# A change to a kernel

A Trainium2 kernel in raw Bass. Each change is traced through the code before it is run; then its result is given, and at the end why.

## The inputs

From the reference program:

~~~python
kernel_name = 'mk_seq_postln_d1_jaxref_r8_4de9b0'
~~~

The reference program's inputs, by name, type and shape:

~~~text
L0_attn_x: float32 [8, 512, 128]
L0_attn_w_qkv: float32 [3072, 128]
L0_attn_w_out: float32 [128, 1024]
L0_attn_b_out: float32 [128]
L0_attn_ln_g: float32 [64]
L0_attn_ln_b: float32 [64]
L0_attn_w1: float32 [16, 64]
L0_attn_b1: float32 [16]
L0_attn_w2: float32 [1, 16]
L0_attn_b2: float32 [1]
L0_ffn_g1: float32 [128]
L0_ffn_Wq: float32 [128, 128]
L0_ffn_Wdkv: float32 [128, 64]
L0_ffn_Wuk: float32 [64, 128]
L0_ffn_Wuv: float32 [64, 128]
L0_ffn_Wo: float32 [128, 128]
L0_ffn_g2: float32 [128]
L0_ffn_gate_w: float32 [128, 8]
L0_ffn_w1: float32 [8, 128, 256]
L0_ffn_w2: float32 [8, 256, 128]
~~~

## The kernel

This version passes the check below. Parts that the changes do not touch are left out, as marked.

~~~python
from contextlib import ExitStack
import numpy as np
import concourse.bass as bass
from concourse import mybir
ALU = mybir.AluOpType
ACT = mybir.ActivationFunctionType
AX = mybir.AxisListType.X
F32 = mybir.dt.float32
F32R = mybir.dt.float32r
BF16 = mybir.dt.bfloat16
NEG_MAX = float(np.finfo(np.float32).min)
ds = bass.ds
B, T, D = 8, 512, 128
P = 128
C = T // P
NC = B * C
H, DH = 16, 64
INNER = H * DH
NI = INNER // P
TOPK = 32
HB = P // TOPK
NH = B // HB
GH = 16
GR0 = 32
LN_EPS = 1e-5
RMS_EPS = 1e-6
MH, MD = 16, 8
LAT = 64
NG = MH // 4
R = 32
SHIFT = 3 * MD
NE, EH = 8, 256
# ... lines 33 to 35 left out
        self.eng, self.sem, self.n, self.base = eng, sem, 0, 0
# ... lines 37 to 40 left out
def head_at(k):
    return 2 * (k % (H // 2)) + k // (H // 2)
def gated_attention(nc, keep, x, xT, wqkvT, woutT, b_out, ln_g, ln_b, w1gT, b1g, w2gT, b2g):
    X, ident, SR, delta = keep["X"], keep["ident"], keep["SR"], keep["delta"]
    ctx = ExitStack()
    with ctx:
        def sb(name, shape, dt=F32):
# ... lines 48 to 56 stand in the diff
        wmean = sb("wmean", [P, 2])
        Wc = sb("Wc", [P, DH])
        w1raw = sb("w1raw", [P, 64])
# ... lines 60 to 70 left out
        selb = sb("selb", [B, B, P])
# ... lines 72 to 98 stand in the diff
        bank = [ctx.enter_context(nc.psum_tensor(f"a{i}", [P, 512], F32)) for i in range(8)]
        ld_gate, ld_zero, ld_x, ld_w = sem("ld_gate"), sem("ld_zero"), sem("ld_x"), sem("ld_w")
        ld_xT = [sem(f"ld_xT{j}") for j in range(4)]
        ld_wq = sem("ld_wq")
        zeroed, consts = sem("zeroed"), sem("consts")
        wc_ready, cb_ps = sem("wc_ready"), sem("cb_ps")
        f_ps, f_sb, g_ps, g_used, std_ready, hpre, gelu, sc_ps = (
# ... lines 106 to 116 stand in the diff
        block = ctx.enter_context(nc.Block())
        @block.sync
        def _(sp):
            sp.dma_start(WQKV[:, 0:INNER], wqkvT[:, 0:INNER]).then_inc(ld_wq, 16)
            sp.dma_start(gcol[0:DH, :], ln_g).then_inc(ld_gate, 16)
            sp.dma_start(gcol[DH:P, :], ln_g).then_inc(ld_gate, 16)
# ... lines 123 to 142 left out
        def _(pool):
# ... lines 144 to 150 left out
            own(pool.memset(w2sel[:, :, :], 0.0))
# ... lines 152 to 158 stand in the diff
            own(pool.memset(ones64[DH:P, GR0:GR0 + GH], 1.0 / DH))
            own(pool.affine_select(out=ident[:, :], in_=ident[:, :], compare_op=ALU.not_equal, fill=1.0, base=0,
                               pattern=[[-1, P]], channel_multiplier=1))
            own(pool.affine_select(out=selb[:, :, :], in_=selb[:, :, :], compare_op=ALU.not_equal, fill=1.0, base=0,
                               pattern=[[-1, B], [0, P]], channel_multiplier=1))
            own(pool.affine_select(out=selh[:, :, :], in_=selh[:, :, :], compare_op=ALU.is_ge, fill=0.0, base=0,
                                   pattern=[[1, NH * P]], channel_multiplier=-TOPK))
            own(pool.affine_select(out=selh[:, :, :], in_=selh[:, :, :], compare_op=ALU.is_ge, fill=0.0,
                               base=TOPK - 1, pattern=[[-1, NH * P]], channel_multiplier=TOPK))
            own(pool.iota(iota32[:, :], pattern=[[1, TOPK]], base=0, channel_multiplier=0,
                      allow_small_or_imprecise_dtypes=True))
# ... lines 170 to 178 stand in the diff
            own(pool.affine_select(out=keep["identb"][:, :], in_=keep["identb"][:, :], compare_op=ALU.not_equal,
                               fill=1.0, base=0, pattern=[[-1, P]], channel_multiplier=1))
            for at in (0, T - P):
                tri = keep["maskb"][:, at:at + P]
# ... lines 183 to 199 stand in the diff
                                       base_all[:, b, :].unsqueeze(1).broadcast_to([P, C, D]), ALU.add))
        @block.tensor
        def _(pe):
            mm = nc.tensor.matmul
# ... lines 204 to 245 left out
            pe.wait_ge(ld_x, 16)
            pe.wait_ge(gr_ready, 1)
            pe.wait_ge(w1_scaled, 1)
            for b in range(B):
                o = (2 * TOPK + 1) * (b % HB)
# ... lines 251 to 319 stand in the diff
            own = Chain(act, act_own)
            for j in range(B // 2):
# ... lines 322 to 324 left out
                A(Fc[:, j % 2, :], bank[j % 2][:, :], ACT.Copy).then_inc(f_sb, 1)
# ... lines 326 to 338 left out
            A(wqkv[:, D:3 * D], bank[5][:, 0:2 * D], ACT.Identity, scale=g1c[:, :]).then_inc(w1_scaled, 1)
            own(A(wqkv[:, 0:D], wqkv[:, 0:D], ACT.Identity, scale=g1c[:, :]))
            own(A(w1raw, w1raw, ACT.Identity, scale=g2c[:, :]))
            A(keep["w1h"][:, :, :], w1raw, ACT.Copy).then_inc(w1_high, 1)
# ... lines 343 to 378 stand in the diff
            own = Chain(dve, dve_own)
# ... lines 380 to 427 left out
            V_.memset(GR[:, :, 2 * TOPK:], 1.0 / T).then_inc(gr_ready, 1)
            dve.wait_ge(sr_ps, 1)
# ... lines 430 to 536 stand in the diff
        upto = 2 * NE if e == NE - 2 else min(2 * NE, 2 * e + 3)
        units += [("hidden", k) for k in range(sum(u[0] == "hidden" for u in units), upto)] + [("down", e)]
    slots = range(UNIT_FROM, UNIT_FROM + SLOTS)
    placed = []
    for slot, (what, n) in zip(slots, units):
# ... lines 542 to 548 left out
def order_of_trip(b):
    units = expert_units()
    steps = []
# ... lines 552 to 555 left out
        for at, what, n in units:
# ... lines 557 to 559 left out
        for kc, at in enumerate(VALUE_AT):
# ... lines 561 to 567 left out
        for kc, at in enumerate(SELECT_AT):
# ... lines 569 to 572 left out
    for slot in range(SLOTS):
# ... lines 574 to 585 left out
        for after, what, k in AT.get(slot, []):
            put(what, b + after, k)
        steps += START.get((b, slot), [])
        experts(slot, ("hidden", "down"))
    return steps
# ... lines 591 to 597 stand in the diff
        def sb(name, shape, dt=F32):
            return ctx.enter_context(nc.sbuf_tensor(name, shape, dt))
# ... lines 600 to 607 stand in the diff
        qT2 = sb("qT2", [P, 2, T], F32R)
# ... lines 609 to 611 left out
        oT = sb("oT", [P, NG, T])
# ... lines 613 to 623 stand in the diff
        lg, lgx, ex = sb("lg", [P, C, NE]), sb("lgx", [P, C, NE]), sb("ex", [P, C, NE])
        before, equal = sb("before", [P, C, NE, NE]), sb("equal", [P, C, NE, NE])
# ... lines 626 to 643 stand in the diff
        trips = [order_of_trip(b) for b in range(-2, B + 2)]
        order = [step for steps in trips for step in steps]
        in_turn = [step for step in order if step[0] in IN_TURN]
        bank_of = {step: (i % BANKS, i // BANKS) for i, step in enumerate(in_turn)}
        def bank(*step):
            return turns[bank_of[step][0]]
        def is_full(*step):
            return full[bank_of[step][0]]
        def is_free(*step):
            return free[bank_of[step][0]]
        def wait_full(eng, *step):
            eng.wait_ge(is_full(*step), bank_of[step][1] + 1)
        def wait_free(eng, *step):
            eng.wait_ge(is_free(*step), bank_of[step][1] + 1)
# ... lines 658 to 663 left out
        def _(sp):
            for b in range(B):
                sp.wait_ge(s["out_ready"], b + 1)
                sp.dma_start(out_v[:, C * b:C * b + C, :], outb[:, :, :]).then_inc(s["out_done"], 16)
            sp.wait_ge(s["out_done"], 16 * B)
        @block.gpsimd
        def _(pool):
            own = Chain(pool, s["own_pool"])
# ... lines 672 to 690 stand in the diff
                    wait(pool, "pv_done", C * (NG * (b - 1) + n + 1))
                    pool.tensor_copy(va[:, :, 4 * n:4 * n + 4, 0:MD],
                                     vstage[:, b % 2, :, 4 * MD * n:4 * MD * n + 4 * MD].rearrange(
                                         "p c (h m) -> p c h m", m=MD)).then_inc(s["v_placed"], 1)
# ... lines 695 to 697 left out
                    pool.tensor_tensor(r2[:, :], me2[:, :], mhalf[:, 0:C], ALU.pow).then_inc(s["r2_ready"], 1)
# ... lines 699 to 725 left out
                    pool.tensor_tensor(rs3[:, :], ve3[:, :], mhalf[:, 0:C], ALU.pow).then_inc(s["rs3_ready"], 1)
        @block.tensor
        def _(pe):
            mm, tr = nc.tensor.matmul, nc.tensor.transpose
            for step in order:
                what, b, n = step
                if what in IN_TURN:
                    into = bank(*step)
                    if bank_of[step][1]:
                        pe.wait_ge(is_free(*step), bank_of[step][1])
# ... lines 736 to 744 stand in the diff
                    for c in range(C):
                        last = tr(into[:, P * c:P * c + P], xr[:, c, :], ident[:, :])
                    last.then_inc(is_full(*step), 1)
# ... lines 748 to 867 left out
        def _(act):
            A = nc.scalar.activation
            for what, b, n in order:
                u = NG * b + n
                if what in ("nextT", "attnT", "tokensT", "keys", "queries", "again"):
                    wait_full(act, what, b, n)
                    src = bank(what, b, n)
                if what == "normalize":
# ... lines 876 to 883 stand in the diff
                    wait_full(act, "qkv", b, n)
                    src = bank("qkv", b, n)
# ... lines 886 to 948 left out
        def _(dve):
            V = nc.vector
            own = Chain(dve, s["own_dve"])
            for what, b, n in order:
# ... lines 953 to 963 left out
                    V.tensor_tensor(xb, xb, bank("apply", b, 0)[:, :].rearrange("p (c d) -> p c d", d=D),
                                    ALU.add).then_inc(is_free("apply", b, 0), 1)
                elif what == "deviations":
# ... lines 967 to 969 left out
                    last.then_inc(s["st1_ready"], 1)
                elif what == "variances":
                    dve.wait_ge(s["st1_ready"], b + 1)
# ... lines 973 to 989 stand in the diff
                    cs, p = SCORES[i]
                    dve.wait_ge(s["s_ps"], SCORE_STEPS * u + i + 1)
# ... lines 992 to 1021 left out
                    V.tensor_copy(lg[:, :, :], bank("logits", b, 0)[:, 0:C * NE].rearrange("p (c e) -> p c e", e=NE)
                                  ).then_inc(is_free("logits", b, 0), 1)
# ... lines 1024 to 1054 left out
                elif what == "sum":
                    if n == 0:
                        dve.wait_ge(s["comb_ready"], b + 1)
                    wait(dve, "prod_used", NE * b + n - 1)
                    wait_full(dve, "down", b, n)
                    V.tensor_tensor(prod[:, n % 2, :, :], bank("down", b, n)[:, :].rearrange("p (c d) -> p c d", d=D),
                                    comb[:, :, n:n + 1].broadcast_to([P, C, D]), ALU.mult).then_inc(is_free("down", b, n), 1)
                elif what == "norm":
# ... lines 1063 to 1069 stand in the diff
                    V.tensor_scalar(ve3[:, :], mv3[:, :, 1], LN_EPS, None, ALU.add).then_inc(s["ve3_ready"], 1)
                elif what == "result":
                    dve.wait_ge(s["rs3_ready"], b + 1)
# ... lines 1073 to 1076 left out
def program(nc, ins, out):
    with ExitStack() as ctx:
        def sb(name, shape, dt=F32):
            return ctx.enter_context(nc.sbuf_tensor(name, shape, dt))
        keep = {
            "X": sb("X", [P, NC, D]),
            "qs": sb("qs", [P, 2, C, MH, R], F32R),
            "ks": sb("ks", [P, 2, C, MH, R], F32R),
            "ident": sb("ident", [P, P]),
            "identb": sb("identb", [P, P], BF16),
            "maskb": sb("maskb", [P, T], BF16),
            "tri": sb("tri", [P, NE, NE]),
            "SR": sb("SR", [P, NH, T]),
            "delta": sb("delta", [P, NH, D]),
            "va": sb("va", [P, C, MH, R]),
            "w1h": sb("w1h", [P, NE, EH], F32R),
            "w1l": sb("w1l", [P, NE, EH], F32R),
# ... lines 1094 to 1105 stand in the diff
                         (keep["g2c"][:, :], ins["g2"]), (keep["wgate"][:, :], ins["gate_w"]),
# ... lines 1107 to 1147 left out
~~~

## The check

Each version is built for the chip and then run in the instruction-level simulator with its race detector on. The run must end, and the outputs must be finite and agree with the reference within bounds. A version can fail by a data race, a semaphore race, a deadlock, NaN or inf, wrong values, a read of memory that it has not written, or a refusal by the build. The simulator fills memory that was never written with NaN and refuses most reads of bytes that still belong to an earlier tile.

## Change 1, to the kernel above

~~~diff
--- before.py
+++ after.py
@@ -48,9 +48,10 @@
             return ctx.enter_context(nc.sbuf_tensor(name, shape, dt))
         def sem(name):
             return ctx.enter_context(nc.semaphore(name))
+        idle_q, idle_k = (keep[n][:, :, :, :, :].bitcast(F32).rearrange("p a c h r -> p (a c h r)") for n in ("qs", "ks"))
         XT = sb("XT", [P, B * T])
         WQKV = sb("WQKV", [P, 3 * INNER])
-        WOUT = sb("WOUT", [P, NI, D])
+        WOUT, V1 = keep["WOUT"], keep["V1"]
         room = sb("room", [P, 8, T])
         Fc, sq, var, hid = (room[:, 2 * i:2 * i + 2, :] for i in range(4))
         wsum = sb("wsum", [P, DH])
@@ -72,27 +73,21 @@
         selh = sb("selh", [B, NH, P])
         rcol = sb("rcol", [P, 1])
         iota32 = sb("iota32", [P, TOPK])
-        scores = sb("scores", [B, T])
-        cur = sb("cur", [B, 2, T])
+        scores, gv, ones512, mask, pos, slot = (idle_q[0:B, T * i:T * i + T] for i in range(6))
+        cur = idle_q[0:B, 6 * T:8 * T].rearrange("b (i t) -> b i t", i=2)
         top8 = sb("top8", [B, 8])
-        gv = sb("gv", [B, T])
-        ones512 = sb("ones512", [B, T])
-        mask = sb("mask", [B, T])
-        pos = sb("pos", [B, T])
-        slot = sb("slot", [B, T])
         slotT = sb("slotT", [P, B, C])
         gT = sb("gT", [P, B, C])
-        GR = sb("GR", [P, NC, 2 * TOPK + 1])
+        GR = idle_k[:, 0:NC * (2 * TOPK + 1)].rearrange("p (i k) -> p i k", i=NC)
         Xg = sb("Xg", [P, B * TOPK])
         Xc = sb("Xc", [P, B * TOPK])
         xm = sb("xm", [P, B])
-        QK = XT[:, :].rearrange("p (i t) -> p i t", t=B * TOPK)
-        V = sb("V", [P, NH, INNER])
-        S0 = Fc.rearrange("p n (h t) -> p n h t", t=TOPK)
-        mx = sb("mx", [P, NH, 6, H])
-        BD = sb("BD", [P, H, P])
+        QK = [XT[:, 0:2 * NI * P].rearrange("p (i t) -> p i t", t=P), keep["QK1"]]
+        V = [sb("V0", [P, INNER]), V1]
+        S0 = room[:, 0, :].rearrange("p (h t) -> p h t", t=TOPK)
+        OT = room[:, 2:4, :].rearrange("p k (q t) -> p (k q) t", t=P)
         BDT = room[:, 4:8, :].rearrange("p k (q t) -> p (k q) t", t=P)
-        OT = sq.rearrange("p k (q t) -> p (k q) t", t=P)
+        mx = sb("mx", [P, 5, H])
         vmT = sb("vmT", [P, NI, B])
         base = sb("base", [B, D])
         base_all = sb("base_all", [P, B, D])
@@ -106,11 +101,11 @@
             sem(n) for n in ("f_ps", "f_sb", "g_ps", "g_used", "std_ready", "hpre", "gelu", "sc_ps"))
         sc_sb, sig, slot_ready, slotT_ps, slotT_sb, sr_ps, sr_sb, gr_ready = (
             sem(n) for n in ("sc_sb", "sig", "slot_ready", "slotT_ps", "slotT_sb", "sr_ps", "sr_sb", "gr_ready"))
+        qk1_sb = sem("qk1_sb")
         xs_ps, xs_sb, qk_ps, q_sb, k_sb, v_ps, v_sb, vm_ps, vm_sb, base_ps, base_sb = (
             sem(n) for n in ("xs_ps", "xs_sb", "qk_ps", "q_sb", "k_sb", "v_ps", "v_sb", "vm_ps", "vm_sb", "base_ps", "base_sb"))
-        s_ps, s_sb, s_shift, s_exp, em, bd_ready, bdT_ps, bdT_sb, o_ps, o_sb, dl_ps, dl_sb = (
-            sem(n) for n in ("s_ps", "s_sb", "s_shift", "s_exp", "em", "bd_ready", "bdT_ps", "bdT_sb", "o_ps", "o_sb",
-                             "dl_ps", "dl_sb"))
+        s_ps, m_ready, s_shift, s_exp, em, bdT_ready, o_ps, o_sb, dl_ps, all_sb = (
+            sem(n) for n in ("s_ps", "m_ready", "s_shift", "s_exp", "em", "bdT_ready", "o_ps", "o_sb", "dl_ps", "all_sb"))
         ld_next = sem("ld_next")
         wqk_ps, w1_scaled, w1_high = sem("wqk_ps"), sem("w1_scaled"), sem("w1_high")
         dve_own, pool_own, act_own = sem("dve_own"), sem("pool_own"), sem("act_own")
@@ -152,7 +147,7 @@
             own(pool.memset(selb[:, :, :], 0.0))
             own(pool.memset(selh[:, :, :], 1.0))
             own(pool.memset(ones8[:, :], 1.0))
-            own(pool.memset(ones512[:, :], 1.0))
+            own(pool.memset(ones512, 1.0))
             own(pool.memset(keep["mhalf"][:, :], -0.5))
             own(pool.memset(keep["tri"][:, :, :], 1.0))
             own(pool.memset(ones64[0:DH, 0:GH], 1.0 / DH))
@@ -170,9 +165,8 @@
             for a in range(HB):
                 own(pool.iota(rcol[TOPK * a:TOPK * (a + 1), :], pattern=[[0, 1]], base=0, channel_multiplier=1,
                           allow_small_or_imprecise_dtypes=True))
-            own(pool.affine_select(out=keep["tri"][:, :, :], in_=keep["tri"][:, :, :], compare_op=ALU.is_gt, fill=0.0,
-                               base=0, pattern=[[1, NE], [-1, NE]], channel_multiplier=0))
-            pool.memset(BD[:, :, :], 0.0).then_inc(consts, 1)
+            pool.affine_select(out=keep["tri"][:, :, :], in_=keep["tri"][:, :, :], compare_op=ALU.is_gt, fill=0.0,
+                               base=0, pattern=[[1, NE], [-1, NE]], channel_multiplier=0).then_inc(consts, 1)
             pool.wait_ge(consts, 1)
             own(pool.memset(keep["identb"][:, :], 0.0))
             own(pool.memset(keep["maskb"][:, :], 0.0))
@@ -183,17 +177,20 @@
                 own(pool.affine_select(out=tri, in_=tri, compare_op=ALU.is_ge, fill=BIG, base=0, pattern=[[-1, P]],
                                        channel_multiplier=1))
             pool.wait_ge(wc_ready, 2)
-            own(pool.memset(keep["qs"][:, :, :, :, :].bitcast(F32), 0.0))
-            own(pool.memset(keep["ks"][:, :, :, :, :].bitcast(F32), 0.0))
-            own(pool.memset(keep["ks"][:, :, :, :, SHIFT:SHIFT + 2].bitcast(F32), 1.0))
-            pool.wait_ge(gr_ready, 1)
             own(pool.memset(keep["va"][:, :, :, :], 0.0))
             own(pool.memset(keep["va"][:, :, :, MD:MD + 1], 1.0))
+            own(pool.memset(keep["BDT1"], 0.0))
+            pool.wait_ge(gr_ready, 1)
+            own(pool.memset(BDT, 0.0))
+            pool.wait_ge(sr_sb, 1)
+            own(pool.memset(keep["qs"][:, :, :, :, :].bitcast(F32), 0.0))
             pool.wait_ge(w1_high, 1)
             own(pool.tensor_tensor(keep["w1l"][:, :, :], keep["w1raw"], keep["w1h"][:, :, :].bitcast(F32),
                                    ALU.subtract))
-            pool.wait_ge(ld_x, 16)
-            pool.wait_ge(base_sb, 2)
+            pool.wait_ge(xs_ps, NH)
+            own(pool.memset(keep["ks"][:, :, :, :, :].bitcast(F32), 0.0))
+            own(pool.memset(keep["ks"][:, :, :, :, SHIFT:SHIFT + 2].bitcast(F32), 1.0))
+            pool.wait_ge(all_sb, 2)
             for b in range(B):
                 ts = slice(C * b, C * b + C)
                 own(pool.tensor_tensor(X[:, ts, :], X[:, ts, :],
@@ -251,69 +248,66 @@
                 for c in range(C):
                     last = mm(bank[4 + b // HB][:, o:o + 2 * TOPK + 1], X[:, C * b + c, :], GR[:, C * b + c, :],
                               start=(c == 0), stop=(c == C - 1))
-            last.then_inc(xs_ps, 1)
+                if b % HB == HB - 1:
+                    last.then_inc(xs_ps, 1)
+            def queries_keys(n, banks):
+                for g in range(4):
+                    for k in range(4):
+                        at = P * (4 * g + k)
+                        last = mm(banks[g][:, P * k:P * k + P], WQKV[:, at:at + P], Xg[:, P * n:P * n + P],
+                                  start=True, stop=True)
+                    last.then_inc(qk_ps, 1)
+            def values(n, banks):
+                for k in range(2):
+                    mm(banks[k][:, :], Xc[:, P * n:P * n + P],
+                       WQKV[:, 2 * INNER + 512 * k:2 * INNER + 512 * k + 512], start=True, stop=True).then_inc(v_ps, 1)
             pe.wait_ge(xs_sb, 1)
             pe.wait_ge(ld_w, 48)
             pe.wait_ge(sr_sb, 1)
-            for i in range(NI):
-                if i >= 4:
-                    pe.wait_ge(q_sb, i - 3)
-                for k in range(2):
-                    n = 2 * i + k
-                    last = mm(bank[i % 4][:, 256 * k:256 * k + 256], WQKV[:, P * n:P * n + P], Xg[:, :],
-                              start=True, stop=True)
-                last.then_inc(qk_ps, 1)
-            for n in range(NH):
-                for k in range(2):
-                    if n == 1:
-                        pe.wait_ge(v_sb, k + 1)
-                    mm(bank[6 + k][:, :], Xc[:, P * n:P * n + P],
-                       WQKV[:, 2 * INNER + 512 * k:2 * INNER + 512 * k + 512], start=True, stop=True).then_inc(v_ps, 1)
+            queries_keys(0, bank[0:4])
+            pe.wait_ge(xs_sb, 2)
             for i in range(NI):
                 last = mm(bank[4][:, B * i:B * i + B], WQKV[:, 2 * INNER + P * i:2 * INNER + P * i + P], xm[:, :],
                           start=True, stop=True)
             last.then_inc(vm_ps, 1)
+            values(0, bank[6:8])
+            pe.wait_ge(q_sb, 2)
+            pe.wait_ge(k_sb, 2)
+            for odd in range(2):
+                rows = slice(DH * odd, DH * odd + DH)
+                for i in range(NI):
+                    for a in range(HB):
+                        at = slice(TOPK * a, TOPK * a + TOPK)
+                        last = mm(bank[odd][at, TOPK * i:TOPK * i + TOPK], QK[0][rows, i, at], QK[0][rows, NI + i, at],
+                                  start=True, stop=True, tile_position=(DH * odd, TOPK * a))
+                last.then_inc(s_ps, 1)
             pe.wait_ge(vm_sb, 1)
             for i in range(NI):
                 mm(bank[5][0:B, 0:D], vmT[:, i, :], WOUT[:, i, :], start=(i == 0), stop=False)
             mm(bank[5][0:B, 0:D], ones8[:, :], bout[:, :], start=False, stop=True).then_inc(base_ps, 1)
+            pe.wait_ge(v_sb, 2)
+            queries_keys(1, [bank[k] for k in (2, 3, 6, 7)])
             pe.wait_ge(base_sb, 1)
             for b in range(B):
                 last = mm(bank[4 + b // 4][:, D * (b % 4):D * (b % 4) + D], selb[:, b, :], base[:, :],
                           start=True, stop=True)
             last.then_inc(base_ps, 1)
-            pe.wait_ge(q_sb, NI // 2)
-            pe.wait_ge(k_sb, NI // 2)
-            pe.wait_ge(v_sb, 4)
-            pe.wait_ge(base_sb, 2)
-            for n in range(NH):
-                for q in range(4):
-                    for k in range(4):
-                        h = head_at(4 * q + k)
-                        rows = slice(DH * (h % 2), DH * (h % 2) + DH)
-                        last = mm(bank[4 * n + q][:, P * k:P * k + P], QK[rows, h // 2, P * n:P * n + P],
-                                  QK[rows, NI + h // 2, P * n:P * n + P], start=True, stop=True)
-                last.then_inc(s_ps, 1)
-            for n in range(NH):
-                pe.wait_ge(bd_ready, n + 1)
-                for q in range(4):
-                    for k in range(4):
-                        last = nc.tensor.transpose(bank[4 * n + q][:, P * k:P * k + P], BD[:, 4 * q + k, :],
-                                                   ident[:, :])
-                    last.then_inc(bdT_ps, 1)
-                pe.wait_ge(bdT_sb, 4 * n + 4)
-                for k in range(H):
-                    h = head_at(k)
-                    i = h // 2
-                    rows = slice(DH * (h % 2), DH * (h % 2) + DH)
-                    last = mm(bank[4 * n + i // 4][rows, P * (i % 4):P * (i % 4) + P], V[:, n, DH * h:DH * h + DH],
-                              BDT[:, k, :], start=True, stop=True)
-                last.then_inc(o_ps, 1)
-                pe.wait_ge(o_sb, 2 * n + 2)
-                for i in range(NI):
-                    last = mm(bank[4 * n + 2][:, 0:D], OT[:, i, :], WOUT[:, i, :], start=(i == 0),
-                              stop=(i == NI - 1))
-                last.then_inc(dl_ps, 1)
+            pe.wait_ge(qk1_sb, 2)
+            values(1, bank[2:4])
+            pe.wait_ge(bdT_ready, 1)
+            pe.wait_ge(all_sb, 2)
+            for k in range(H):
+                h = head_at(k)
+                i = h // 2
+                rows = slice(DH * (h % 2), DH * (h % 2) + DH)
+                last = mm(bank[4 + i // 4][rows, P * (i % 4):P * (i % 4) + P], V[0][:, DH * h:DH * h + DH],
+                          BDT[:, k, :], start=True, stop=True)
+            last.then_inc(o_ps, 1)
+            pe.wait_ge(o_sb, 2)
+            pe.wait_ge(qk1_sb, 4)
+            for i in range(NI):
+                last = mm(bank[6][:, 0:D], OT[:, i, :], WOUT[:, i, :], start=(i == 0), stop=(i == NI - 1))
+            last.then_inc(dl_ps, 1)
         @block.scalar
         def _(act):
             A = nc.scalar.activation
@@ -343,36 +337,36 @@
             A(wqkv[:, 0:D], wqkv[:, 0:D], ACT.Copy, scale=MD ** -0.5)
             A(wgate[:, :], wgate[:, :], ACT.Identity, scale=g2c[:, :])
             A(wexp2[:, :, :, :], wexp2[:, :, :, :], ACT.Copy, scale=0.5)
-            act.wait_ge(xs_ps, 1)
-            for i in range(NI // 2, NI):
-                act.wait_ge(qk_ps, i + 1)
-                A(QK[:, 2 * i:2 * i + 2, :], bank[i % 4][:, :].rearrange("p (k t) -> p k t", k=2),
+            for g in range(2, 4):
+                act.wait_ge(qk_ps, g + 1)
+                A(QK[0][:, 4 * g:4 * g + 4, :], bank[g][:, :].rearrange("p (k t) -> p k t", k=4),
                   ACT.Copy).then_inc(k_sb, 1)
-            for n in range(NH):
-                for k in range(2):
-                    act.wait_ge(v_ps, 2 * n + k + 1)
-                    A(V[:, n, 512 * k:512 * k + 512], bank[6 + k][:, :], ACT.Copy).then_inc(v_sb, 1)
-            def exponentials(n):
-                act.wait_ge(s_shift, 2 * n + 1)
-                A(mx[:, n, 1, :], mx[:, n, 0, :], ACT.Exp, scale=-1.0).then_inc(em, 1)
-                act.wait_ge(s_shift, 2 * n + 2)
-                A(S0[:, n, :, :], S0[:, n, :, :], ACT.Exp).then_inc(s_exp, 1)
-            exponentials(0)
-            for n in range(NH):
-                for q in range(4):
-                    act.wait_ge(bdT_ps, 4 * n + q + 1)
-                    if n and q == 0:
-                        act.wait_ge(o_ps, 1)
-                    A(BDT[:, 4 * q:4 * q + 4, :], bank[4 * n + q][:, :].rearrange("p (k t) -> p k t", k=4),
-                      ACT.Copy).then_inc(bdT_sb, 1)
-                if n == 0:
-                    exponentials(1)
-                act.wait_ge(o_ps, n + 1)
-                if n:
-                    act.wait_ge(dl_ps, 1)
-                for i in range(2):
-                    A(OT[:, 4 * i:4 * i + 4, :], bank[4 * n + i][:, :].rearrange("p (k t) -> p k t", k=4),
-                      ACT.Copy).then_inc(o_sb, 1)
+            for k in range(2):
+                act.wait_ge(v_ps, k + 1)
+                A(V[0][:, 512 * k:512 * k + 512], bank[6 + k][:, :], ACT.Copy).then_inc(v_sb, 1)
+            def other_half(g, of):
+                act.wait_ge(qk_ps, 4 + g + 1)
+                A(QK[1][:, 4 * g:4 * g + 4, :], of[:, :].rearrange("p (k t) -> p k t", k=4), ACT.Copy,
+                  scale=DH ** -0.5 if g < 2 else 1.0).then_inc(qk1_sb, 1)
+            act.wait_ge(m_ready, 1)
+            A(mx[:, 1, :], mx[:, 0, :], ACT.Exp, scale=-1.0).then_inc(em, 1)
+            act.wait_ge(s_shift, 1)
+            A(S0, S0, ACT.Exp).then_inc(s_exp, 1)
+            other_half(0, bank[2])
+            other_half(1, bank[3])
+            other_half(2, bank[6])
+            act.wait_ge(base_ps, 2)
+            for n in range(2):
+                A(base_all[:, 4 * n:4 * n + 4, :], bank[4 + n][:, :].rearrange("p (b d) -> p b d", b=4),
+                  ACT.Copy).then_inc(all_sb, 1)
+            other_half(3, bank[7])
+            for k in range(2):
+                act.wait_ge(v_ps, 2 + k + 1)
+                A(V[1][:, 512 * k:512 * k + 512], bank[2 + k][:, :], ACT.Copy).then_inc(v_sb, 1)
+            act.wait_ge(o_ps, 1)
+            for i in range(2):
+                A(OT[:, 4 * i:4 * i + 4, :], bank[4 + i][:, :].rearrange("p (k t) -> p k t", k=4),
+                  ACT.Copy).then_inc(o_sb, 1)
         @block.vector
         def _(dve):
             V_ = nc.vector
@@ -430,107 +424,106 @@
             for n in range(NH):
                 last = V_.tensor_scalar(SR[:, n, :], bank[2 + n][:, :], rcol[:, :], None, ALU.is_equal)
             last.then_inc(sr_sb, 1)
-            dve.wait_ge(xs_ps, 1)
             for n in range(NH):
+                dve.wait_ge(xs_ps, n + 1)
                 v = bank[4 + n][:, 0:HB * (2 * TOPK + 1)].rearrange("p (b k) -> p b k", b=HB)
                 o = slice(P * n, P * n + P)
                 V_.tensor_copy(Xg[:, o].rearrange("p (b k) -> p b k", b=HB), v[:, :, 0:TOPK])
                 V_.tensor_copy(Xc[:, o].rearrange("p (b k) -> p b k", b=HB), v[:, :, TOPK:2 * TOPK])
-                last = V_.tensor_copy(xm[:, HB * n:HB * n + HB], v[:, :, 2 * TOPK])
-            last.then_inc(xs_sb, 1)
-            for i in range(NI // 2):
-                dve.wait_ge(qk_ps, i + 1)
-                V_.tensor_scalar(QK[:, 2 * i:2 * i + 2, :], bank[i % 4][:, :].rearrange("p (k t) -> p k t", k=2),
+                V_.tensor_copy(xm[:, HB * n:HB * n + HB], v[:, :, 2 * TOPK]).then_inc(xs_sb, 1)
+            for g in range(2):
+                dve.wait_ge(qk_ps, g + 1)
+                V_.tensor_scalar(QK[0][:, 4 * g:4 * g + 4, :], bank[g][:, :].rearrange("p (k t) -> p k t", k=4),
                                  DH ** -0.5, None, ALU.mult).then_inc(q_sb, 1)
             dve.wait_ge(vm_ps, 1)
             V_.tensor_copy(vmT[:, :, :], bank[4][:, 0:NI * B].rearrange("p (i b) -> p i b", b=B)).then_inc(vm_sb, 1)
+            m, e_, total, r, u = (mx[:, k, :] for k in range(5))
+            for odd in range(2):
+                heads = slice(NI * odd, NI * odd + NI)
+                src = bank[odd][:, 0:NI * TOPK].rearrange("p (k t) -> p k t", t=TOPK)
+                dve.wait_ge(s_ps, odd + 1)
+                last = V_.tensor_reduce(m[:, heads], src, AX, ALU.max)
+            own(last)
+            V_.tensor_scalar(m, m, 0.0, None, ALU.max).then_inc(m_ready, 1)
+            dve.wait_ge(m_ready, 1)
+            for odd in range(2):
+                heads = slice(NI * odd, NI * odd + NI)
+                src = bank[odd][:, 0:NI * TOPK].rearrange("p (k t) -> p k t", t=TOPK)
+                last = V_.tensor_tensor(S0[:, heads, :], src, m[:, heads].unsqueeze(2).broadcast_to([P, NI, TOPK]),
+                                        ALU.subtract)
+            last.then_inc(s_shift, 1)
             dve.wait_ge(base_ps, 1)
             V_.tensor_copy(base[:, :], bank[5][0:B, 0:D]).then_inc(base_sb, 1)
-            dve.wait_ge(base_ps, 2)
-            for n in range(2):
-                last = V_.tensor_copy(base_all[:, 4 * n:4 * n + 4, :],
-                                      bank[4 + n][:, :].rearrange("p (b d) -> p b d", b=4))
-            last.then_inc(base_sb, 1)
-            for n in range(NH):
-                m, e_, s, r, u, _ = (mx[:, n, k, :] for k in range(6))
-                dve.wait_ge(s_ps, n + 1)
-                for q in range(4):
-                    for a in range(HB):
-                        rows = slice(TOPK * a, TOPK * a + TOPK)
-                        last = V_.tensor_copy(S0[rows, n, 4 * q:4 * q + 4, :],
-                                              bank[4 * n + q][rows, :].rearrange("p (k t) -> p k t", k=4)[:, :, rows])
-                own(last)
-                own(V_.tensor_reduce(m, S0[:, n, :, :], AX, ALU.max))
-                V_.tensor_scalar(m, m, 0.0, None, ALU.max).then_inc(s_shift, 1)
-                dve.wait_ge(s_shift, 2 * n + 1)
-                V_.tensor_tensor(S0[:, n, :, :], S0[:, n, :, :], m.unsqueeze(2).broadcast_to([P, H, TOPK]),
-                                 ALU.subtract).then_inc(s_shift, 1)
-                dve.wait_ge(em, n + 1)
-                dve.wait_ge(s_exp, n + 1)
-                own(V_.tensor_reduce(s, S0[:, n, :, :], AX, ALU.add))
-                own(V_.scalar_tensor_tensor(out=s, in0=e_, scalar=float(T - TOPK), in1=s, op0=ALU.mult, op1=ALU.add))
-                own(V_.reciprocal(r, s))
-                V_.tensor_tensor(u, e_, r, ALU.mult)
-                own(V_.tensor_tensor(S0[:, n, :, :], S0[:, n, :, :], r.unsqueeze(2).broadcast_to([P, H, TOPK]),
-                                     ALU.mult))
-                if n:
-                    dve.wait_ge(bdT_ps, 4)
-                for a in range(HB):
-                    rows = slice(TOPK * a, TOPK * a + TOPK)
-                    last = V_.tensor_tensor(BD[rows, :, rows], S0[rows, n, :, :],
-                                            u[rows].unsqueeze(2).broadcast_to([TOPK, H, TOPK]), ALU.subtract)
-                last.then_inc(bd_ready, 1)
-            for n in range(NH):
-                dve.wait_ge(dl_ps, n + 1)
-                V_.tensor_copy(delta[:, n, :], bank[4 * n + 2][:, 0:D]).then_inc(dl_sb, 1)
+            dve.wait_ge(em, 1)
+            dve.wait_ge(s_exp, 1)
+            own(V_.tensor_reduce(total, S0, AX, ALU.add))
+            V_.tensor_tensor(S0, S0, e_.unsqueeze(2).broadcast_to([P, H, TOPK]), ALU.subtract)
+            own(V_.scalar_tensor_tensor(out=total, in0=e_, scalar=float(T - TOPK), in1=total, op0=ALU.mult,
+                                        op1=ALU.add))
+            own(V_.reciprocal(r, total))
+            own(V_.tensor_tensor(S0, S0, r.unsqueeze(2).broadcast_to([P, H, TOPK]), ALU.mult))
+            for a in range(HB):
+                rows = slice(TOPK * a, TOPK * a + TOPK)
+                last = V_.transpose(BDT[rows, :, rows], S0[rows, :, :])
+            last.then_inc(bdT_ready, 1)
+            dve.wait_ge(dl_ps, 1)
+            V_.tensor_copy(delta[:, 0, :], bank[6][:, 0:D])
 SCORES = [(cs, p) for cs in ((0, 1), (2,), (3,)) for p in (0, 1)]
 WEIGHTS = [(kcs, p) for kcs in ((0,), (1,), (2, 3)) for p in (1, 0)]
 SCORE_STEPS, WEIGHT_STEPS = len(SCORES), len(WEIGHTS)
 SLOTS = NG * WEIGHT_STEPS
-AHEAD = 9
+AHEAD = 12
 HALF = T // 2
 SELECT_AT = (2, 4, 6, 6)
 VALUE_AT = (3, 5, 6, 7)
 ADD_LAG = 2
 UNIT_FROM = 12
-IN_TURN = ("apply", "turn", "attnT", "project", "tokensT", "logits", "again", "keys", "queries", "nextT", "qkv", "hidden",
+IN_TURN = ("apply", "half scores", "half outputs", "half delta", "turn", "attnT", "project", "tokensT", "logits", "again", "keys", "queries", "nextT", "qkv", "hidden",
            "down")
 BANKS = 3
 AT = {
+    0: [(0, "shift", 1)],
+    1: [(0, "again", 1)],
     2: [(-1, "turn", 0)],
-    3: [(-1, "turn", 1), (0, "values", 3), (0, "shift", 1)],
-    4: [(-1, "turn", 2), (0, "again", 1)],
-    5: [(-1, "turn", 3)],
-    6: [(-1, "attnT", 0)],
-    7: [(-1, "project", 0), (-1, "statistics", 0), (0, "keys", 3)],
-    8: [(-1, "moments", 0), (-1, "root", 0), (0, "queries", 3)],
-    9: [(1, "values", 0), (-1, "scale", 0), (-1, "residuals", 0), (0, "shift", 2)],
-    10: [(-1, "tokensT", 0), (-1, "split", 0), (0, "again", 2)],
+    3: [(-1, "turn", 1), (0, "values", 3)],
+    4: [(-1, "turn", 2), (0, "keys", 3)],
+    5: [(-1, "turn", 3), (0, "queries", 3)],
+    6: [(-1, "attnT", 0), (0, "shift", 2)],
+    7: [(-1, "project", 0), (-1, "statistics", 0), (0, "again", 2)],
+    8: [(-1, "moments", 0), (-1, "root", 0)],
+    9: [(1, "values", 0), (-1, "scale", 0), (-1, "residuals", 0), (1, "keys", 0)],
+    10: [(-1, "tokensT", 0), (-1, "split", 0), (1, "queries", 0)],
     11: [(-1, "logits", 0), (-1, "rank", 0)],
-    12: [(-1, "compare", 0), (1, "keys", 0)],
-    13: [(-1, "count", 0), (-1, "combine", 0), (1, "queries", 0), (2, "next", 0)],
+    12: [(0, "shift", 3), (-1, "compare", 0)],
+    13: [(0, "again", 3), (-1, "count", 0), (-1, "combine", 0), (2, "next", 0)],
     14: [(-2, "norm", 0), (-2, "norm root", 0)],
-    15: [(1, "values", 1), (2, "nextT", 0), (-2, "result", 0), (0, "shift", 3)],
-    16: [(0, "again", 3)],
-    18: [(2, "qkv", 0), (2, "parts", 0)],
-    19: [(1, "keys", 1), (2, "qkv", 1), (2, "parts", 1)],
-    20: [(1, "queries", 1), (2, "qkv", 2), (2, "parts", 2)],
-    21: [(1, "values", 2), (2, "qkv", 3), (2, "parts", 3), (1, "shift", 0)],
-    22: [(1, "again", 0)],
+    15: [(1, "values", 1), (2, "nextT", 0), (-2, "result", 0)],
+    16: [(1, "keys", 1)],
+    17: [(1, "queries", 1)],
+    18: [(1, "shift", 0), (2, "qkv", 0), (2, "parts", 0)],
+    19: [(1, "again", 0), (2, "qkv", 1), (2, "parts", 1)],
+    20: [(2, "qkv", 2), (2, "parts", 2)],
+    21: [(1, "values", 2), (2, "qkv", 3), (2, "parts", 3)],
+    22: [(1, "keys", 2)],
+    23: [(1, "queries", 2)],
 }
-AT[1] = [(0, "keys", 2)]
-AT[2].append((0, "queries", 2))
 START = {}
 LATER = {2: (0, 1), 3: (0, 12), 4: (1, 1), 5: (2, 1), 6: (3, 1), 7: (4, 1)}
+OTHER_HALF = {(0, 4): [("half scores", 0)], (0, 5): [("half scores", 1)], (0, 6): [("half exponentials", 0)],
+              (0, 7): [("half sums", 0)], (0, 8): [("half weights", 0)], (0, 9): [("half turned", 0)],
+              (0, 10): [("half turned", 1)], (0, 16): [("half outputs", 0)], (0, 17): [("half outputs", 1)],
+              (0, 18): [("half delta", 0)]}
 def layer_norm(b, apply, deviations, variances, offset):
     for at, steps in ((apply, ["apply"]), (deviations, ["deviations"]), (variances, ["variances", "first root"]),
-                      (offset, ["offset", "normalize", "scale root"])):
+                      (offset, ["offset", "normalize"])):
         START.setdefault(at, []).extend((what, b, 0) for what in steps)
 layer_norm(0, (-2, 8), (-2, 8), (-2, 8), (-2, 10))
 layer_norm(1, (-2, 9), (-2, 9), (-2, 9), (-1, 11))
 for b in range(2, B):
     trip, slot = LATER[b]
     layer_norm(b, *((trip, slot + i) for i in range(4)))
+for at, steps in OTHER_HALF.items():
+    START.setdefault(at, []).extend((what, 0, n) for what, n in steps)
 def expert_units():
     units = []
     for e in range(NE):
@@ -591,7 +584,8 @@
 def causal_attention_and_experts(nc, keep, out):
     X, ident, identb, maskb = keep["X"], keep["ident"], keep["identb"], keep["maskb"]
     qs, ks, mhalf, tri, SR, delta = (keep[n] for n in ("qs", "ks", "mhalf", "tri", "SR", "delta"))
-    wqkv, wo, va, hid = (keep[n] for n in ("wqkv", "wo", "va", "hid"))
+    wqkv, wo, va, late = (keep[n] for n in ("wqkv", "wo", "va", "late"))
+    WOUT, QK1, V1, S1, BDT1, OT1 = (keep[n] for n in ("WOUT", "QK1", "V1", "S1", "BDT1", "OT1"))
     w1h, w1l, wexp2, wgate = (keep[n] for n in ("w1h", "w1l", "wexp2", "wgate"))
     ctx = ExitStack()
     with ctx:
@@ -600,8 +594,8 @@
         def sem(name):
             return ctx.enter_context(nc.semaphore(name))
         st1, mv1 = sb("st1", [P, C, 6]), sb("mv1", [P, 2, C, 2])
-        ve1, rs1, off1 = sb("ve1", [P, 2, C]), sb("rs1", [P, 2, C]), sb("off1", [P, 2, C])
-        sq1, me1, r1 = sb("sq1", [P, 2, C]), sb("me1", [P, 2, C]), sb("r1", [P, 2, C])
+        ve1, rs1 = sb("ve1", [P, 2, 2, C]), sb("rs1", [P, 2, 2, C])
+        rv1, off1 = sb("rv1", [P, 2, C]), sb("off1", [P, 2, C])
         xr = sb("xr", [P, C, D])
         xrT = sb("xrT", [P, T])
         qT = sb("qT", [P, 2, T], F32R)
@@ -613,11 +607,15 @@
         rden = sb("rden", [P, C, MH])
         attn = sb("attn", [P, C, D])
         attnT = sb("attnT", [P, T])
-        x2 = sb("x2", [P, C, D])
-        prod = sb("prod", [P, 2, C, D])
-        t = sb("t", [P, C, D])
-        tT = sb("tT", [P, T])
-        junk, ms2, r2 = sb("junk", [P, C, D]), sb("ms2", [P, C]), sb("r2", [P, C])
+        hid = late[:, 0:4, :].rearrange("p (a k) t -> p a k t", a=2)
+        tanh = late[:, 4:6, :]
+        prod = late[:, 6:8, :].rearrange("p a (c d) -> p a c d", d=D)
+        junk = late[:, 8, :].rearrange("p (c d) -> p c d", d=D)
+        acc = late[:, 9:11, :].rearrange("p a (c d) -> p a c d", d=D)
+        x2, t, outb = (late[:, k, :].rearrange("p (c d) -> p c d", d=D) for k in (11, 12, 14))
+        tT = late[:, 13, :]
+        mh = sb("mh", [P, 5, H])
+        ms2, r2 = sb("ms2", [P, C]), sb("r2", [P, C])
         me2 = sb("me2", [P, C])
         st3, mv3, ve3, rs3 = sb("st3", [P, C, 6]), sb("mv3", [P, C, 2]), sb("ve3", [P, C]), sb("rs3", [P, C])
         off3 = sb("off3", [P, C])
@@ -626,18 +624,15 @@
         rank, top1 = sb("rank", [P, C, NE]), sb("top1", [P, C])
         wsum, wrec = sb("wsum2", [P, C]), sb("wrec", [P, C])
         comb = sb("comb", [P, C, NE])
-        tanh = sb("tanh", [P, 2, T])
         vstage = sb("vstage", [P, 2, C, D])
         tTh, tTl = sb("tTh", [P, T], F32R), sb("tTl", [P, T], F32R)
-        acc = sb("acc", [P, 2, C, D])
-        outb = sb("outb", [P, C, D])
         psS = ctx.enter_context(nc.psum_tensor("psS", [P, 2, 512], F32))
         psW = ctx.enter_context(nc.psum_tensor("psW", [P, 2, 512], F32))
         psV = ctx.enter_context(nc.psum_tensor("psV", [P, 512], F32))
         turns = [ctx.enter_context(nc.psum_tensor(f"turn{k}", [P, 512], F32)) for k in range(BANKS)]
-        names = """st1_ready ve1_ready rs1_ready off1_ready x_ready me1_ready r1_ready xr_ready v_placed s_ps max_ready
+        names = """st1_ready ve1_ready rs1_ready off1_ready x_ready half_em half_exp half_T xr_ready v_placed s_ps max_ready
             shift_ready st_ps exp_ready masked pv_done oT_sb high_ready prod_used both_ready ms2_ready
-            r2_ready t_ready tT_split lg_shift lg_exp comb_ready tanh_ready ve3_ready rs3_ready off3_ready
+            r2_ready t_ready tT_split lg_shift lg_exp comb_ready tanh_ready st3_ready ve3_ready rs3_ready off3_ready
             out_ready out_done own_pool own_dve""".split()
         s = {n: sem(n) for n in names}
         full, free = [sem(f"full{k}") for k in range(BANKS)], [sem(f"free{k}") for k in range(BANKS)]
@@ -672,19 +667,16 @@
             for what, b, n in order:
                 if what == "first root":
                     pool.wait_ge(s["ve1_ready"], b + 1)
-                    pool.tensor_tensor(rs1[:, b % 2, :], ve1[:, b % 2, :], mhalf[:, 0:C],
+                    pool.tensor_tensor(rs1[:, b % 2, :, :].rearrange("p k c -> p (k c)"),
+                                       ve1[:, b % 2, :, :].rearrange("p k c -> p (k c)"), mhalf[:, :],
                                        ALU.pow).then_inc(s["rs1_ready"], 1)
-                elif what == "scale root":
-                    pool.wait_ge(s["me1_ready"], b + 1)
-                    pool.tensor_tensor(r1[:, b % 2, :], me1[:, b % 2, :], mhalf[:, 0:C],
-                                       ALU.pow).then_inc(s["r1_ready"], 1)
                 elif what == "next":
                     pool.wait_ge(s["x_ready"], b + 1)
-                    pool.wait_ge(s["r1_ready"], b + 1)
+                    pool.wait_ge(s["rs1_ready"], b + 1)
                     if b:
                         wait_full(pool, "nextT", b - 1, 0)
                     pool.tensor_tensor(xr[:, :, :], X[:, C * b:C * b + C, :],
-                                       r1[:, b % 2, :].unsqueeze(2).broadcast_to([P, C, D]),
+                                       rs1[:, b % 2, 1, :].unsqueeze(2).broadcast_to([P, C, D]),
                                        ALU.mult).then_inc(s["xr_ready"], 1)
                 elif what == "values":
                     wait_free(pool, "qkv", b, C - 1)
@@ -736,9 +728,34 @@
                 if what == "apply":
                     i, a = divmod(b, HB)
                     rows = slice(TOPK * a, TOPK * a + TOPK)
+                    if i:
+                        wait_free(pe, "half delta", 0, 0)
                     for c in range(C):
                         last = mm(into[:, D * c:D * c + D], SR[rows, i, P * c:P * c + P], delta[rows, i, :],
                                   start=True, stop=True, tile_position=(TOPK * a, 0))
+                    last.then_inc(is_full(*step), 1)
+                elif what == "half scores":
+                    rows = slice(DH * n, DH * n + DH)
+                    for i in range(NI):
+                        for a in range(HB):
+                            at = slice(TOPK * a, TOPK * a + TOPK)
+                            last = mm(into[at, TOPK * i:TOPK * i + TOPK], QK1[rows, i, at], QK1[rows, NI + i, at],
+                                      start=True, stop=True, tile_position=(DH * n, TOPK * a))
+                    last.then_inc(is_full(*step), 1)
+                elif what == "half outputs":
+                    pe.wait_ge(s["half_T"], 2)
+                    for k in range(H):
+                        h = head_at(k)
+                        i, rows = h // 2 - 4 * n, slice(DH * (h % 2), DH * (h % 2) + DH)
+                        if 0 <= i < 4:
+                            last = mm(into[rows, P * i:P * i + P], V1[:, DH * h:DH * h + DH], BDT1[:, k, :],
+                                      start=True, stop=True)
+                    last.then_inc(is_full(*step), 1)
+                elif what == "half delta":
+                    for i in range(2):
+                        wait_free(pe, "half outputs", 0, i)
+                    for i in range(NI):
+                        last = mm(into[:, 0:D], OT1[:, i, :], WOUT[:, i, :], start=(i == 0), stop=(i == NI - 1))
                     last.then_inc(is_full(*step), 1)
                 elif what == "nextT":
                     pe.wait_ge(s["xr_ready"], b + 1)
@@ -876,8 +893,17 @@
                     act.wait_ge(s["off1_ready"], b + 1)
                     for c in range(C):
                         last = A(X[:, C * b + c, :], X[:, C * b + c, :], ACT.Identity, bias=off1[:, b % 2, c:c + 1],
-                                 scale=rs1[:, b % 2, c:c + 1])
+                                 scale=rs1[:, b % 2, 0, c:c + 1])
                     last.then_inc(s["x_ready"], 1)
+                elif what == "half exponentials":
+                    for i in range(2):
+                        wait_free(act, "half scores", 0, i)
+                    A(mh[:, 1, :], mh[:, 0, :], ACT.Exp, scale=-1.0).then_inc(s["half_em"], 1)
+                    A(S1, S1, ACT.Exp).then_inc(s["half_exp"], 1)
+                elif what == "half outputs":
+                    wait_full(act, "half outputs", 0, n)
+                    A(OT1[:, 4 * n:4 * n + 4, :], bank("half outputs", 0, n)[:, :].rearrange("p (k t) -> p k t", k=4),
+                      ACT.Copy).then_inc(is_free("half outputs", 0, n), 1)
                 elif what == "nextT":
                     A(xrT[:, :], src[:, :], ACT.Copy).then_inc(is_free(what, b, n), 1)
                 elif what == "parts":
@@ -973,17 +999,42 @@
                     for c in range(C):
                         last = V.bn_aggr(mv1[:, b % 2, c, :], st1[:, c, :])
                     own(last)
-                    V.tensor_scalar(ve1[:, b % 2, :], mv1[:, b % 2, :, 1], LN_EPS, None,
+                    own(V.tensor_scalar(ve1[:, b % 2, 0, :], mv1[:, b % 2, :, 1], LN_EPS, None, ALU.add))
+                    own(V.reciprocal(rv1[:, b % 2, :], ve1[:, b % 2, 0, :]))
+                    own(V.tensor_tensor(rv1[:, b % 2, :], rv1[:, b % 2, :], mv1[:, b % 2, :, 1], ALU.mult))
+                    V.tensor_scalar(ve1[:, b % 2, 1, :], rv1[:, b % 2, :], RMS_EPS, None,
                                     ALU.add).then_inc(s["ve1_ready"], 1)
                 elif what == "offset":
                     dve.wait_ge(s["rs1_ready"], b + 1)
                     V.scalar_tensor_tensor(out=off1[:, b % 2, :], in0=mv1[:, b % 2, :, 0], scalar=-1.0,
-                                           in1=rs1[:, b % 2, :], op0=ALU.mult,
+                                           in1=rs1[:, b % 2, 0, :], op0=ALU.mult,
                                            op1=ALU.mult).then_inc(s["off1_ready"], 1)
-                    own(V.tensor_tensor(sq1[:, b % 2, :], rs1[:, b % 2, :], rs1[:, b % 2, :], ALU.mult))
-                    own(V.tensor_tensor(sq1[:, b % 2, :], sq1[:, b % 2, :], mv1[:, b % 2, :, 1], ALU.mult))
-                    V.tensor_scalar(me1[:, b % 2, :], sq1[:, b % 2, :], RMS_EPS, None,
-                                    ALU.add).then_inc(s["me1_ready"], 1)
+                elif what == "half scores":
+                    heads = slice(NI * n, NI * n + NI)
+                    src = bank("half scores", 0, n)[:, 0:NI * TOPK].rearrange("p (k t) -> p k t", t=TOPK)
+                    wait_full(dve, "half scores", 0, n)
+                    own(V.tensor_reduce(mh[:, 0, heads], src, AX, ALU.max))
+                    own(V.tensor_scalar(mh[:, 0, heads], mh[:, 0, heads], 0.0, None, ALU.max))
+                    V.tensor_tensor(S1[:, heads, :], src, mh[:, 0, heads].unsqueeze(2).broadcast_to([P, NI, TOPK]),
+                                    ALU.subtract).then_inc(is_free("half scores", 0, n), 1)
+                elif what == "half sums":
+                    dve.wait_ge(s["half_em"], 1)
+                    dve.wait_ge(s["half_exp"], 1)
+                    own(V.tensor_reduce(mh[:, 2, :], S1, AX, ALU.add))
+                    V.tensor_tensor(S1, S1, mh[:, 1, :].unsqueeze(2).broadcast_to([P, H, TOPK]), ALU.subtract)
+                    own(V.scalar_tensor_tensor(out=mh[:, 2, :], in0=mh[:, 1, :], scalar=float(T - TOPK), in1=mh[:, 2, :],
+                                               op0=ALU.mult, op1=ALU.add))
+                    own(V.reciprocal(mh[:, 3, :], mh[:, 2, :]))
+                elif what == "half weights":
+                    own(V.tensor_tensor(S1, S1, mh[:, 3, :].unsqueeze(2).broadcast_to([P, H, TOPK]), ALU.mult))
+                elif what == "half turned":
+                    for a in (2 * n, 2 * n + 1):
+                        rows = slice(TOPK * a, TOPK * a + TOPK)
+                        last = V.transpose(BDT1[rows, :, rows], S1[rows, :, :])
+                    last.then_inc(s["half_T"], 1)
+                elif what == "half delta":
+                    wait_full(dve, "half delta", 0, 0)
+                    V.tensor_copy(delta[:, 1, :], bank("half delta", 0, 0)[:, 0:D]).then_inc(is_free("half delta", 0, 0), 1)
                 elif what == "maximum":
                     g, i = divmod(n, SCORE_STEPS)
                     u = NG * b + g
@@ -1063,7 +1114,9 @@
                     dve.wait_ge(s["prod_used"], NE * b + NE)
                     for c in range(C):
                         last = V.bn_stats(st3[:, c, :], acc[:, b % 2, c, :])
-                    own(last)
+                    last.then_inc(s["st3_ready"], 1)
+                elif what == "norm root":
+                    dve.wait_ge(s["st3_ready"], b + 1)
                     for c in range(C):
                         last = V.bn_aggr(mv3[:, c, :], st3[:, c, :])
                     own(last)
@@ -1094,12 +1147,19 @@
             "wexp2": sb("wexp2", [P, NE, 2, D]),
             "wgate": sb("wgate", [P, NE]),
             "g2c": sb("g2c", [P, 1]),
-            "hid": sb("hid2", [P, 2, 2, T]),
-            "mhalf": sb("mhalf", [P, NC]),
+            "QK1": sb("QK1", [P, 2 * NI, P]),
+            "mhalf": sb("mhalf", [P, 2 * C]),
         }
         keep.update(wqkv=sb("wqkv", [P, 3 * D]), wo=sb("wo", [P, D]), wd=sb("wd", [LAT, D]),
                     wu=sb("wu", [LAT, 2, D]), g1c=sb("g1c", [P, 1]))
-        keep["w1raw"] = keep["hid"][:, :, :, :].rearrange("p a k t -> p (a k t)").rearrange("p (e h) -> p e h", e=NE)
+        late = sb("late", [P, 15, T])
+        keep["late"] = late
+        keep["w1raw"] = late[:, 0:4, :].rearrange("p k t -> p (k t)").rearrange("p (e h) -> p e h", e=NE)
+        keep["BDT1"] = late[:, 4:8, :].rearrange("p k (q t) -> p (k q) t", t=P)
+        keep["S1"] = late[:, 8, :].rearrange("p (h t) -> p h t", t=TOPK)
+        keep["OT1"] = late[:, 9:11, :].rearrange("p k (q t) -> p (k q) t", t=P)
+        keep["V1"] = late[:, 11:13, :].rearrange("p k t -> p (k t)")
+        keep["WOUT"] = late[:, 13:15, :].rearrange("p k (q d) -> p (k q) d", d=D)
         keep["loads"] = [(keep["wd"][:, :], ins["WdkvT"]), (keep["wu"][:, 0, :], ins["Wuk"]),
                          (keep["wu"][:, 1, :], ins["Wuv"]), (keep["g1c"][:, :], ins["g1"]),
                          (keep["wqkv"][:, 0:D], ins["Wq"]), (keep["wo"][:, :], ins["Wo"]),
~~~

### Trace

1. The diff, in order.
   - Phase 1 names move. `scores`, `gv`, `ones512`, `mask`, `pos`, `slot` and `cur` go onto `qs`, and `GR` onto `ks`. `WOUT` and `V1` go onto `late`; `QK` is split. `S0`, `OT` and `BDT` are in `room`, and `BD` is gone.
   - Semaphores: `qk1_sb`, `m_ready`, `bdT_ready`, `all_sb` are new; `bd_ready`, `bdT_ps`, `bdT_sb`, `s_sb`, `dl_sb` go.
   - Pool: the `BD` memset goes, so `consts` rides on the `tri` select. Memsets of `BDT1` and `BDT` are new; those of `qs` and `ks` move.
   - PE, Act and DVE: the first half runs in phase 1, with 32x32 score tiles and DVE transposes. The second half's queries, keys and values are also prepared there.
   - Schedule: `AHEAD` is 12, `AT` is shifted, and there are "half ..." steps.
   - Phase 2: `late` carries `hid`, `tanh`, `prod`, `junk`, `acc`, `x2`, `t`, `tT`, `outb`; "scale root" merges into "first root"; `st3_ready` is new; `mhalf` shrinks to 8 columns.

2. Sizes of the aliases. `qs` holds 2*4*16*32 = 4096 columns. The six T-wide views take 0 to 3071 and `cur` takes 3072 to 4095, so it fits exactly. `GR` takes 32*65 = 2080 of the 4096 in `ks`. `QK[0]` needs 2*8*128 = 2048 of the 4096 columns in `XT`. `late` has 15 rows: `w1raw` 0-3, `BDT1` 4-7, `S1` 8, `OT1` 9-10, `V1` 11-12, `WOUT` 13-14. No two overlap in phase 1.

3. Does the moved `qs` memset erase a live `slot` or `gv`? Pool first does `pool.wait_ge(sr_sb, 1)`. DVE raises that after `sr_ps`, and after its in-order `gr_ready` memset, by which point the selection products have been consumed. The `ks` memset follows `pool.wait_ge(xs_ps, NH)`: the PE increments it at b = 3 and at b = 7, so 2 means every `GR` read is over. Both close on those waits.

4. Score banks. `queries_keys(0, bank[0:4])` raises `qk_ps` to 4. DVE frees banks 0-1 (`q_sb` to 2), Act frees 2-3 (`k_sb` to 2), and the PE waits for both before writing scores into banks 0-1. The second set uses banks 2, 3, 6, 7; 6 and 7 are covered by `v_sb` at 2, and 2 and 3 by `k_sb`. `values(1, bank[2:4])` waits `qk1_sb` at 2, after `other_half(0)` and `other_half(1)`. `bank[6]` for the delta waits `qk1_sb` at 4, which covers `other_half(2)`. Banks 4-5 for the outputs wait `all_sb` at 2. No bank is left open.

5. Deadlock between Act and PE? Act waits `m_ready`, then `s_shift`, then `qk_ps` at 5, 6 and 7, then `base_ps` at 2. The PE issues the second set after `v_sb` at 2, which Act gave before waiting on `m_ready`. DVE gives `base_sb` after `s_shift`, without needing `em`. The PE then raises `base_ps` to 2, Act gives `all_sb` and the last `qk1_sb`, and `values(1)` already has its 2. No cycle appears.

6. The removed `BD` block. Previously `pool.memset(BD[:, :, :], 0.0).then_inc(consts, 1)` published the zeros, and every `BDT` element was then written by Act from a full transpose. Now `BDT` must itself hold zeros off the diagonal blocks. Pool does
   `pool.wait_ge(gr_ready, 1)` / `own(pool.memset(BDT, 0.0))`,
   and DVE writes
   `V_.transpose(BDT[rows, :, rows], S0[rows, :, :])` for a = 0 to 3.
   For a = 0 this covers partitions 0-31, columns 0-31 of each of 16 blocks; for a = 3, partitions 96-127, columns 96-127. Each lies inside the memset's range, so the two writes overlap and need an order: memset first.

7. What supplies that order? The memset starts only after `gr_ready`, so the link must come from a wait reached after that point.
   - DVE's waits from `gr_ready` to the transpose are all printed: `sr_ps`, `xs_ps`, `qk_ps`, `vm_ps`, `s_ps`, `m_ready`, `base_ps`, `em`, `s_exp`, and its own chain on `dve_own`. They are raised by the PE, Act or DVE.
   - Pool's `own` increments `pool_own`. After `consts`, the printed Pool lines increment nothing that another engine's printed line waits on. `sr_sb`, `w1_high`, `xs_ps` and `all_sb` are waits by Pool, the wrong direction.

8. Can the link be indirect? PE waits after `gr_ready` are printed: `w1_scaled`, `xs_sb`, `ld_w`, `sr_sb`, `q_sb`, `k_sb`, `vm_sb`, `v_sb`, `base_sb`, `qk1_sb`, `bdT_ready`, `all_sb`, `o_sb`; none comes from Pool. Act's printed tail waits on PE and DVE semaphores. A few Act lines before `w1_scaled` are left out, and they would have to wait on `pool_own`; nothing printed suggests it. The Trainium skill's overview states that engines run in parallel and synchronise only through semaphores, so being early in time is not an order.

9. The reader of `BDT`. The PE does `pe.wait_ge(bdT_ready, 1)` and then reads whole blocks `BDT[:, k, :]`, zeros included. `bdT_ready` covers DVE's four transposes, not Pool's memset, so the PE read is unordered with the memset too. If Pool were late, diagonal blocks would be erased or stale `var`/`hid` values read.

10. The sibling `BDT1` is different. Its memset is in phase 1 and its transposes are in phase 2, a separate `nc.Block()`. The same boundary serves `delta[:, 0, :]`, which lost `dl_sb`.

11. Phase 2, briefly. "half outputs" waits `half_T` at 2, and the two "half turned" steps raise it twice. "half delta" waits for both outputs to be freed, and `apply` with i = 1 first occurs at trip 1, after (0, 18), behind `wait_free(pe, "half delta", 0, 0)`. `mhalf` at 8 columns matches the 2*C flattening of `rs1`. For the schedule, scores ahead by 12 slots need `keys` and `queries` at 9 and 10 before 12, which holds. The depth of the `kT` buffer is left out, so the earlier `keys` steps cannot be settled.

12. Weighing. The bank reuse and `qs`/`ks` aliases close on waits. The Pool memset of `BDT` against DVE's transposes and the PE's reads has no printed order. The missing edge does not depend on the schedule, and a race detector should report it before any value is compared. The forecast is a data race on `BDT`.

Verdict before the run: it fails with a data race (chance of passing: 17 in 100).

### Result

The version failed with a data race.

~~~text
RaceCondition: Single-core race (core 0)
WRITE(room) without proper synchronization with prior op WRITE(room) which is Pool instruction #38, but this WRITE is only synchronized with Pool instructions through #29.
Prior Instruction I-166 :  PL Memset wait:S[gr_ready]>=1 out=[dt.float32@room_set+2048:[[4096, 128], [1, 2048]]] mode=Const constant=0  update:S[pool_own]++1
Current Instruction I-621 : DVE StreamTranspose wait:S[dve_own]>=23 out=[dt.float32@room_set+2048:[[4096, 32], [128, 16], [1, 32]]] in=[dt.float32@room_set:[[4096, 32], [1, 512]]] 
~~~

## Trying a fix

Steps 7 and 12 found this: no printed wait orders Pool's `BDT` memset (I-166, #38) before DVE's transpose (I-621, synchronized only through #29). A Pool-to-DVE semaphore before the transposes also covers step 9's PE reads through `bdT_ready`; `BDT1` crosses blocks.

~~~diff
--- before.py
+++ after.py
@@ -102,5 +102,5 @@
         sc_sb, sig, slot_ready, slotT_ps, slotT_sb, sr_ps, sr_sb, gr_ready = (
             sem(n) for n in ("sc_sb", "sig", "slot_ready", "slotT_ps", "slotT_sb", "sr_ps", "sr_sb", "gr_ready"))
-        qk1_sb = sem("qk1_sb")
+        qk1_sb, bdT_zeroed = sem("qk1_sb"), sem("bdT_zeroed")
         xs_ps, xs_sb, qk_ps, q_sb, k_sb, v_ps, v_sb, vm_ps, vm_sb, base_ps, base_sb = (
             sem(n) for n in ("xs_ps", "xs_sb", "qk_ps", "q_sb", "k_sb", "v_ps", "v_sb", "vm_ps", "vm_sb", "base_ps", "base_sb"))
@@ -182,5 +182,5 @@
             own(pool.memset(keep["BDT1"], 0.0))
             pool.wait_ge(gr_ready, 1)
-            own(pool.memset(BDT, 0.0))
+            pool.memset(BDT, 0.0).then_inc(bdT_zeroed, 1)
             pool.wait_ge(sr_sb, 1)
             own(pool.memset(keep["qs"][:, :, :, :, :].bitcast(F32), 0.0))
@@ -463,4 +463,5 @@
             own(V_.reciprocal(r, total))
             own(V_.tensor_tensor(S0, S0, r.unsqueeze(2).broadcast_to([P, H, TOPK]), ALU.mult))
+            dve.wait_ge(bdT_zeroed, 1)
             for a in range(HB):
                 rows = slice(TOPK * a, TOPK * a + TOPK)
~~~

The memset raises `bdT_zeroed` on completion, and DVE waits for it before all four transposes, so their writes and then the PE reads follow the zeros. No cycle arises: Pool needs only `wc_ready` and `gr_ready`, both due before the second-half work. One semaphore is added while several went. The main risk is a later fault in phase 2, where the new schedule meets buffer depths that are left out. Chance of passing: 77 in 100.

The patched version passed the check.

The pass confirms that ordering the `BDT` zeros before the transposes removes the race; the patched version was not run on a chip. It cures the fault and keeps the change. The forecast's "Pool needs only `wc_ready` and `gr_ready`" is too narrow: Pool also reaches `pool.wait_ge(consts, 1)` and its `own` chain first, and some earlier Pool lines are left out.

## Why change 1 failed

The rule is in the Trainium skill's overview: engines run in parallel and synchronize only through semaphores. Before the change the zeros were in `BD`, and `pool.memset(BD[:, :, :], 0.0).then_inc(consts, 1)` published them; Act then wrote `BDT` whole. The change moved the zeros to `BDT` and dropped that publication. On a chip a late memset could erase weights; that it would be late is not run.

The trace in hindsight. The forecast of a data race on `BDT` was right, and steps 6 and 7 decided it. The message settles the doubt of step 8 about left-out Act lines: no order reached DVE through them. Step 9's second pair, the memset against the PE's reads, is not named by the message; the patched version orders it through `bdT_zeroed` and then `bdT_ready`. Step 11 left the `kT` depth open on left-out lines; the patched version shows no fault there.

To carry over. When a change moves the fill of a buffer that another engine then writes in part, look for an order from the completion of the fill to the first of those writes, for example a semaphore that the fill raises and the writer waits on, directly or through a chain of other engines' waits, or a block boundary between the two; a wait in front of the fill orders only its start.
